# A change to a kernel

A Trainium2 kernel in raw Bass. Each change is traced through the code before it is run; then its result is given, and at the end why.

## The inputs

From the reference program:

~~~python
kernel_name = 'mk_prb_d1_jaxref_r8_0b5f7f'
~~~

The reference program's inputs, by name, type and shape:

~~~text
L0_attn_x: float32 [16, 256, 128]
L0_attn_Wqkv: float32 [128, 384]
L0_attn_bqkv: float32 [384]
L0_attn_Wout: float32 [128, 128]
L0_attn_bout: float32 [128]
L0_attn_omega: float32 [2, 16, 8, 32]
L0_attn_quad_nodes: float32 [2]
L0_attn_quad_weights: float32 [2]
L0_ffn_gamma_x: float32 [128]
L0_ffn_gamma_slot: float32 [128]
L0_ffn_slot_embeds: float32 [8, 64, 128]
L0_ffn_w1: float32 [128, 512]
L0_ffn_w2: float32 [512, 128]
~~~

## The kernel

This version passes the check below. Parts that the changes do not touch are left out, as marked.

~~~python
from contextlib import ExitStack
import concourse.bass as bass
from concourse import mybir
F32 = mybir.dt.float32
F32R = mybir.dt.float32r
F16 = mybir.dt.float16
BF16 = mybir.dt.bfloat16
ALU = mybir.AluOpType
ACT = mybir.ActivationFunctionType
AX_X = mybir.AxisListType.X
B, T, C = 16, 256, 128
HEADS, HD = 16, 8
R, M = 2, 32
GROUPS = HEADS // 4
QUADS = 4
TILES = T // 128
SLOTS = 512
NCH = SLOTS // 128
HID = 512
MCH = HID // 128
LN_EPS = 1e-5
NORM_FLOOR = 1e-24
VAR_FLOOR = NORM_FLOOR * LN_EPS / C
# ... lines 24 to 37 left out
def after(eng, sem, value):
    if isinstance(value, int) and value <= 0:
        return
    eng.wait_ge(sem, value)
def hold(eng, sem, value):
    if isinstance(value, int) and value <= 0:
        return
    eng.wait_ge(sem, value)
    eng.nop(nofuse=True)
def v_col(a):
    return (HD + 1) * (a % 2)
# ... lines 49 to 55 left out
def run_rows(eng, row):
    for u in range(2):
        row((0, u), u == 0, True, True)
    with eng.Fori(1, B // 2 - 1) as i:
        for u in range(2):
            row((i, u), False, True, True)
    for u in range(2):
        row((B // 2 - 1, u), False, u == 0, False)
def build(nc, x, Wqkv, bqkv, Wout, bout, omega, nodes, weights, gamma_x, gamma_slot, slot_embeds,
          w1, w2, out):
    with ExitStack() as ctx:
        def sb(name, shape, dt=F32):
            return ctx.enter_context(nc.sbuf_tensor(name, shape, dt))
        def pb(name, shape):
            return ctx.enter_context(nc.psum_tensor(name, shape, F32))
        def sem(name):
            return ctx.enter_context(nc.semaphore(name))
# ... lines 73 to 75 left out
        wqkv_f = sb("wqkv_f", [128, 384])
        wqkv_hi = sb("wqkv_hi", [128, 384], F32R)
        wqkv_lo = sb("wqkv_lo", [128, 384], F32R)
        w1_f = sb("w1_f", [128, HID])
        w1_hi = sb("w1_hi", [128, HID], F32R)
        w1_lo = sb("w1_lo", [128, HID], F32R)
        w2_sb = sb("w2_sb", [128, MCH, 128])
        wout_sb = sb("wout_sb", [128, 128])
        bqkv_bc = sb("bqkv_bc", [128, 384])
        bout_bc = sb("bout_bc", [128, 128])
        gx_bc = sb("gx_bc", [128, 128])
        gx_col = sb("gx_col", [128, 1])
# ... lines 88 to 93 stand in the diff
        node_c = sb("node_c", [128, 1])
        weight_c = sb("weight_c", [128, 1])
        weight_pos = sb("weight_pos", [128, 1])
        node_b = sb("node_b", [128, R])
        node_b2 = sb("node_b2", [128, R])
        om_scale = sb("om_scale", [128, R])
        coef = sb("coef", [128, 1])
        coef_pos = sb("coef_pos", [128, 1])
        coef_ln = sb("coef_ln", [128, 1])
        f_bias = sb("f_bias", [128, 1])
        f_low = sb("f_low", [128, 1])
        f_high = sb("f_high", [128, 1])
        omega_f = sb("omega_f", [128, GROUPS, 128])
        omega_st = sb("omega_st", [128, GROUPS, 128], F16)
        xin = sb("xin", [128, 2, TILES, C])
        xres = sb("xres", [128, 2, TILES, C])
        bn6 = sb("bn6", [128, TILES, 6])
        mv = sb("mv", [128, TILES, 2])
        small = sb("small", [128, 12, 64])
        junk = sb("junk", [128, NCH, C])
        xg = sb("xg", [128, 2, TILES, C + 1])
# ... lines 115 to 121 left out
        vw = sb("vw", [128, 2, TILES, HEADS, 32])
# ... lines 123 to 128 left out
        attn = sb("attn", [128, TILES, C])
# ... lines 130 to 133 left out
        comb_t = sb("comb_t", [128, NCH, T])
        slot_rs = sb("slot_rs", [128, 2, 2])
        slot_v = sb("slot_v", [128, NCH, 128])
        slot_hi = sb("slot_hi", [128, SLOTS], F32R)
        slot_lo = sb("slot_lo", [128, SLOTS], F32R)
        hid_t = sb("hid_t", [128, MCH, SLOTS])
        proc = sb("proc", [128, NCH, 129])
        comb_rs = sb("comb_rs", [128, TILES])
        ffn_res = sb("ffn_res", [128, 2, TILES, C])
        out_sb = sb("out_sb", [128, 2, TILES, C])
        p_s = pb("p_s", [128, 2, 512])
        p_t = pb("p_t", [128, 2, 512])
        x01 = pb("x01", [128, 2, 512])
        x23 = pb("x23", [128, 2, 512])
        d_qkv = sem("d_qkv")
# ... lines 149 to 154 stand in the diff
        d_bo = sem("d_bo")
        om_zero = sem("om_zero")
        d_x = [sem(f"d_x{u}") for u in range(2)]
        d_out = [sem(f"d_out{u}") for u in range(2)]
        pool_id = sem("pool_id")
        vz_const = sem("vz_const")
        wq_split = sem("wq_split")
        w1_split = sem("w1_split")
        gs_s = sem("gs_s")
        f_in = sem("f_in")
        f_root = sem("f_root")
        f_pos = sem("f_pos")
        f_ln = sem("f_ln")
        f_ok = sem("f_ok")
        om_s = sem("om_s")
        s_zero = sem("s_zero")
        se_ss = sem("se_ss")
        se_cl = sem("se_cl")
        se_a = sem("se_a")
        se_nw = sem("se_nw")
        se_ok = sem("se_ok")
        se_t = sem("se_t")
        se_h = sem("se_h")
# ... lines 178 to 183 left out
        xr_ok = sem("xr_ok")
# ... lines 185 to 238 left out
        prs_ok = sem("prs_ok")
        fi_ok = sem("fi_ok")
        rf_ok = sem("rf_ok")
        o1_ok = sem("o1_ok")
        o2_ok = sem("o2_ok")
        VE, VL, VY, VT, SG, NQ, NM, NL, NY, NT, CS, CT_ = range(12)
        def stacked(a):
            return stack[:, :, :, :, :, a, :].rearrange("p j k g u d -> p (j k g u) d")
        def parted():
            return qk_n[:, :, :].rearrange("p j (h d) -> p (j h) d", d=16)
        def home(b, g):
# ... lines 250 to 259 stand in the diff
                                      omega[r].rearrange("(g q) d m -> q d g m", q=4)[2 * u + h]).then_inc(d_om, 16)
        def squares(eng, b):
            hold(eng, qkvs_ok, count(b, 1, 1))
            eng.tensor_tensor(qk_sq[:, :, :], qkv[:, :, 0:256], qkv[:, :, 0:256], ALU.mult).then_inc(sq_ok, 1)
        def qk_apply(eng, b):
            hold(eng, qk_nw, count(b, 3, 3))
            rn = small[:, NT, :].rearrange("p (j h a) -> p j h a", j=2, a=1).broadcast_to([128, 2, 32, HD])
            eng.tensor_tensor(qk_n[:, :, :].rearrange("p j (h d) -> p j h d", d=HD),
                              qkv[:, :, 0:256].rearrange("p j (h d) -> p j h d", d=HD), rn,
                              ALU.mult).then_inc(qkn_ok, 1)
        def stack_low(eng, b):
            hold(eng, sthi_ok, count(b, 1, 1))
            hold(eng, d_st, count(b, 16, 0))
            hold(eng, qkn_ok, count(b, 1, 1))
            eng.tensor_tensor(stacked(1), parted(), stacked(0), ALU.subtract).then_inc(stlo_ok, 1)
        block = ctx.enter_context(nc.Block())
        @block.sync
        def _(sp):
            def load_x(b, off):
                hold(sp, xg_ok, count(b, 1, -1))
                hold(sp, xr_ok, count(b, 1, -1))
                v = x[bass.ds(off, T), :].rearrange("(a p) c -> p a c", p=64)
                sp.dma_start(xin[0:64, b[1], :, :], v[:, 0:4:3, :]).then_inc(d_x[b[1]], 16)
                sp.dma_start(xin[64:128, b[1], :, :], v[:, 1:3, :]).then_inc(d_x[b[1]], 16)
            def store(b, off):
                hold(sp, o2_ok, count(b, 1, 1))
                v = out[bass.ds(off, T), :].rearrange("(a p) c -> p a c", p=64)
                sp.dma_start(v[:, 0:4:3, :], out_sb[0:64, b[1], :, :]).then_inc(d_out[b[1]], 16)
                sp.dma_start(v[:, 1:3, :], out_sb[64:128, b[1], :, :]).then_inc(d_out[b[1]], 16)
            def turn_stack(b):
                hold(sp, sthi_ok, count(b, 1, 1))
                hold(sp, stlo_ok, count(b, 1, 1))
                hold(sp, stcp_ok, count(b, 1, 1))
                hold(sp, ft_ok, count(b, 4, -4))
                hold(sp, fg_ok, count(b, 4, -4))
                sp.dma_start_transpose(stack_t[:, b[1], :, :, :, :].rearrange("p j k g t -> p (j k g) t"),
                                       stack[:, :, :, :, :, :, :].rearrange("p j k g u a d -> p (j k g u a d)")
                                       ).then_inc(d_st, 16)
            def place(b, k):
                i, u = b
                if isinstance(i, int):
                    return (2 * i + u + k) * T
                return sp.snap(i * (2 * T) + (u + k) * T)
            def spread(dst, src, n):
                return sp.dma_start(dst[:, :], src.rearrange("(a n) -> a n", a=1).broadcast_to([dst.shape[0], n]))
# ... lines 305 to 324 stand in the diff
            turn_stack((0, 0))
            def row(b, first, nxt, nxt2):
                if nxt2:
                    load_x(step(b, 2), place(b, 2))
                if not first:
                    turn_stack(b)
                if not first and not is_row(b, 1):
                    store(step(b, -2), place(b, -2))
            run_rows(sp, row)
            for u in range(2):
                store((B // 2 - 1, u), (B - 2 + u) * T)
            for u in range(2):
                sp.wait_ge(d_out[u], 16 * B)
# ... lines 338 to 343 stand in the diff
            pool.memset(causal[:, :], 1.0).then_inc(pool_id, 1)
            pool.wait_ge(pool_id, 2)
            pool.affine_select(out=ident[:, :], in_=ident[:, :], compare_op=ALU.is_equal, fill=0.0, base=0,
                               pattern=[[-1, 128]], channel_multiplier=1).then_inc(pool_id, 1)
            for o in (0, 256):
                last = pool.affine_select(out=causal[:, o:o + 128], in_=causal[:, o:o + 128], compare_op=ALU.is_ge,
                                          fill=0.0, base=0, pattern=[[1, 128]], channel_multiplier=-1)
            last.then_inc(pool_id, 1)
            pool.wait_ge(pool_id, 4)
            pool.memset(s_sb[:, 0, 0, :], 0.0).then_inc(s_zero, 1)
            pool.wait_ge(s_zero, 1)
            pool.memset(causal[0:64, 320:384], 0.0).then_inc(s_zero, 1)
            pool.memset(causal[64:128, 256:320], 1.0).then_inc(s_zero, 1)
            pool.wait_ge(s_zero, 3)
# ... lines 358 to 364 stand in the diff
                last = pool.memset(vw[:, :, :, QUADS * a:QUADS * a + QUADS, one:one + 1], 1.0)
            last.then_inc(vz_const, 1)
            pool.wait_ge(vz_const, 2)
            def residual(b):
                hold(pool, d_x[b[1]], landed(b, 1))
                hold(pool, o1_ok, count(b, 1, -1))
                pool.tensor_tensor(xres[:, b[1], :, :], xin[:, b[1], :, :],
                                   bout_bc[:, :].rearrange("p (a c) -> p a c", a=1).broadcast_to([128, TILES, C]),
                                   ALU.add).then_inc(xr_ok, 1)
            def place_v(b):
                hold(pool, qkvs_ok, count(b, 1, 1))
                hold(pool, cx_ok, count(b, 4, -4))
                for a in range(4):
                    heads = slice(QUADS * a, QUADS * a + QUADS)
                    c = 256 + 32 * a
                    last = pool.tensor_copy(vw[:, b[1], :, heads, v_col(a):v_col(a) + HD],
                                            qkv[:, :, c:c + 32].rearrange("p j (h d) -> p j h d", d=HD))
                last.then_inc(v_ok, 1)
            def mask_pair(b, p):
                hold(pool, ev_ok, count(b, 2, p - 5))
                v = s_sb[:, p, :, :].rearrange("p k (a t) -> p k a t", t=128)[:, :, 0:3:2, :]
                m = causal[:, :].rearrange("p (k a t) -> p k a t", k=1, t=128)[:, :, 0:3:2, :].broadcast_to(
                    [128, 2, 2, 128])
                pool.tensor_tensor(v, v, m, ALU.mult).then_inc(mb_ok, 1)
            def mask_b(b, p):
                hold(pool, eb_ok, count(b, 6, p + 1))
# ... lines 391 to 405 stand in the diff
                    mask_pair(bp, 6)
                    mask_pair(bp, 7)
                if nxt:
                    residual(b1)
                    squares(pool, b1)
                mask_b(b, 0)
                mask_b(b, 1)
                if nxt:
                    qk_apply(pool, b1)
                    stack_low(pool, b1)
                    place_v(b1)
# ... lines 417 to 420 left out
            run_rows(pool, row)
# ... lines 422 to 424 left out
            pool.tensor_tensor(v, v, m, ALU.mult).then_inc(mb_ok, 1)
        @block.scalar
        def _(act):
            def ln_exp(src, log, y, w, done, got):
                nc.scalar.activation(small[:, log, 0:w], small[:, src, 0:w], ACT.Ln).then_inc(done, 1)
                after(act, done, got)
                nc.scalar.activation(small[:, y, 0:w], small[:, log, 0:w], ACT.Exp, scale=-0.5).then_inc(done, 1)
# ... lines 432 to 434 left out
            def xt_high(b):
                after(act, tr_ok, count(b, 1, 1))
                src = p_t if is_row(b, 1) else x01
                nc.scalar.activation(xt_hi[:, b[1], :], src[:, 0, 0:T], ACT.Copy).then_inc(xth_ok, 1)
            def qk_root(b):
                after(act, red_ok, count(b, 2, 2))
                ln_exp(NM, NL, NY, 64, qk_a, count(b, 2, 1))
            def stack_high(b):
                after(act, qkn_ok, count(b, 1, 1))
                after(act, d_st, count(b, 16, 0))
                nc.scalar.activation(stacked(0), parted(), ACT.Copy).then_inc(sthi_ok, 1)
            def feature_exp(b, p):
                after(act, cl_ok, count(b, 8, p + 1))
                after(act, sb_ok, count(b, 8, p - 3))
                nc.scalar.activation(feat[:, p % 4, :], arg[:, p % 4, :], ACT.Exp, bias=f_bias[:, 0:1]).then_inc(fe_ok, 1)
            def evac_b(b, p):
                after(act, sb_ok, count(b, 8, p + 1))
                after(act, cx_ok, count(b, 4, p // 2 - 3))
                nc.scalar.activation(s_sb[:, p, 1, :], (p_s, p_t)[p % 2][:, 1, 0:384], ACT.Copy).then_inc(eb_ok, 1)
            def evac_pair(b, p):
# ... lines 455 to 457 left out
                nc.scalar.activation(s_sb[:, p, :, :], (p_s, p_t)[p % 2][:, :, 0:384], ACT.Copy).then_inc(ev_ok, 1)
            def ctx_copy(b, g):
                after(act, cx_ok, count(b, 4, 2 * g + 2))
                after(act, ct_ok, count(b, 1, 0))
                nc.scalar.activation(ctx_sb[:, g, :].rearrange("p (j t) -> p j t", j=TILES), home(b, g)[:, :, 384:512],
                                     ACT.Copy).then_inc(cs_ok, 1)
            def attn_copy(b):
                after(act, ab_ok, count(b, 1, 1))
                after(act, wo_ok, count(b, 1, 0))
                nc.scalar.activation(attn_t[:, :], x23[:, 1, 0:T], ACT.Copy).then_inc(as_ok, 1)
            def dispatch_exp(b):
                for j in range(TILES):
                    after(act, shd_ok, count(b, 2, j + 1))
                    nc.scalar.activation(disp[:, j, :], x01[:, j, :], ACT.Exp).then_inc(ed_ok, 1)
            def combine_exp(b):
                after(act, shc_ok, count(b, 1, 1))
                nc.scalar.activation(comb_t[:, :, :], x23[:, :, :], ACT.Exp).then_inc(ec_ok, 1)
            def slots_high(b):
                after(act, slt_ok, count(b, 1, 1))
                nc.scalar.activation(slot_hi[:, :], x01[:, 0, :], ACT.Copy).then_inc(slh_ok, 1)
            def gelu(b, half):
                after(act, hd_ok, count(b, 2, half + 1))
                nc.scalar.activation(hid_t[:, 2 * half:2 * half + 2, :], (x01, x23)[half][:, :, :],
                                     ACT.Gelu).then_inc(ge_ok, 1)
            def proc_copy(b, h):
                after(act, pr_ok, count(b, 2, h + 1))
                nc.scalar.activation(proc[:, 2 * h:2 * h + 2, 0:C],
                                     x01[:, h, 0:256].rearrange("p (c d) -> p c d", d=C), ACT.Copy).then_inc(prs_ok, 1)
            def spread(dst, src, n):
# ... lines 487 to 519 stand in the diff
                b1, b2, bp = step(b, 1), step(b, 2), step(b, -1)
                if first:
                    xt_high(b1)
                else:
                    evac_pair(bp, 6)
                    evac_pair(bp, 7)
                    ctx_copy(bp, 0)
                dispatch_exp(b)
                combine_exp(b)
                feature_exp(b, 0)
                feature_exp(b, 1)
                if nxt2:
# ... lines 532 to 537 left out
                if not first:
                    ctx_copy(bp, 1)
                if nxt:
                    qk_root(b1)
# ... lines 542 to 552 left out
                if not first:
# ... lines 554 to 561 left out
            run_rows(act, row)
# ... lines 563 to 565 left out
            nc.scalar.activation(s_sb[:, 6, 1, :], p_s[:, 1, 0:384], ACT.Copy).then_inc(te_ok, 1)
# ... lines 567 to 569 left out
        def _(dve):
            def newton(src, y, t, w, done, base, extra):
                ys, ts = small[:, y, 0:w], small[:, t, 0:w]
                nc.vector.scalar_tensor_tensor(ts, ys, -0.5, ys, ALU.mult, ALU.mult).then_inc(done, 1)
                after(dve, done, count(base, 3, extra - 2))
                nc.vector.tensor_tensor(ts, ts, small[:, src, 0:w], ALU.mult).then_inc(done, 1)
                after(dve, done, count(base, 3, extra - 1))
                nc.vector.scalar_tensor_tensor(ts, ts, 1.5, ys, ALU.add, ALU.mult).then_inc(done, 1)
                after(dve, done, count(base, 3, extra))
            def ln_stats(b):
                after(dve, d_x[b[1]], landed(b, 1))
                for j in range(TILES):
                    last = nc.vector.bn_stats(bn6[:, j, :], xin[:, b[1], j, :])
                last.then_inc(ln_s, 1)
                hold(dve, ln_s, count(b, 3, 1))
                for j in range(TILES):
                    last = nc.vector.bn_aggr(mv[:, j, :], bn6[:, j, :])
                last.then_inc(ln_s, 1)
                after(dve, ln_s, count(b, 3, 2))
                nc.vector.tensor_scalar(small[:, VE, 0:2], mv[:, :, 1], LN_EPS, None, ALU.add)
                nc.vector.tensor_scalar(small[:, VE, 2:4], mv[:, :, 1], VAR_FLOOR, None, ALU.max).then_inc(ln_s, 1)
            def ln_apply(b):
# ... lines 592 to 595 left out
                for j in range(TILES):
                    last = nc.vector.tensor_scalar(xg[:, b[1], j, 0:C], xin[:, b[1], j, :], mv[:, j, 0:1],
                                                   small[:, VT, 2 + j:3 + j], ALU.subtract, ALU.mult)
                last.then_inc(xg_ok, 1)
                for j in range(TILES):
                    last = nc.vector.tensor_scalar(small[:, SG, j:j + 1], small[:, VT, j:j + 1],
                                                   small[:, VE, 2 + j:3 + j], small[:, VT, 2 + j:3 + j],
                                                   ALU.mult, ALU.mult)
                last.then_inc(sg_ok, 1)
            def xt_low(b):
                after(dve, xth_ok, count(b, 1, 1))
                src = p_t if is_row(b, 1) else x01
                nc.vector.tensor_tensor(xt_lo[:, b[1], :], src[:, 0, 0:T], xt_hi[:, b[1], :].bitcast(F32),
                                        ALU.subtract).then_inc(xtl_ok, 1)
            def qkv_bias(b):
                after(dve, sg_ok, count(b, 1, 1))
                after(dve, v_ok, count(b, 1, 0))
                after(dve, qkn_ok, count(b, 1, 0))
                for j in range(TILES):
                    after(dve, qkv_ok, count(b, 2, j + 1))
                    last = nc.vector.scalar_tensor_tensor(qkv[:, j, :], x23[:, j, 0:384], small[:, SG, j:j + 1],
                                                          bqkv_bc[:, :], ALU.mult, ALU.add)
                last.then_inc(qkvs_ok, 1)
            def qk_norms(b):
                after(dve, sq_ok, count(b, 1, 1))
                nc.vector.tensor_reduce(small[:, NQ, :], qk_sq[:, :, :].rearrange("p j (h d) -> p (j h) d", d=HD),
                                        AX_X, ALU.add).then_inc(red_ok, 1)
                after(dve, red_ok, count(b, 2, 1))
                nc.vector.tensor_scalar(small[:, NM, :], small[:, NQ, :], NORM_FLOOR, None,
                                        ALU.max).then_inc(red_ok, 1)
            def qk_newton(b):
                after(dve, qk_a, count(b, 2, 2))
                after(dve, red_ok, count(b, 2, 2))
                newton(NM, NY, NT, 64, qk_nw, b, 3)
# ... lines 630 to 636 left out
            def evac_a(b, p):
                after(dve, sa_ok, count(b, 8, p + 1))
                after(dve, cx_ok, count(b, 4, p // 2 - 3))
                nc.vector.tensor_tensor(s_sb[:, p, 0, :], (p_s, p_t)[p % 2][:, 0, 0:384], causal[:, :],
                                        ALU.mult).then_inc(ea_ok, 1)
            def ctx_norm(b):
                after(dve, ct_ok, count(b, 1, 1))
                t = x23[:, 0, :].rearrange("p (g j q r) -> p g j q r", g=2, j=TILES, q=QUADS)
                for j in range(TILES):
                    last = nc.vector.tensor_scalar(
                        den[:, j, :].rearrange("p (g k q) -> p g q k", g=2, q=QUADS),
                        t[:, :, j, :, HD:HD + 10:9], DEN_FLOOR, None, ALU.max)
                last.then_inc(dn_ok, 1)
# ... lines 650 to 653 left out
                for a in range(4):
                    rows = t[:, a // 2, :, :, v_col(a):v_col(a) + HD]
                    rn = rden[:, :, QUADS * a:QUADS * a + QUADS].rearrange("p j (q d) -> p j q d", d=1).broadcast_to(
                        [128, TILES, QUADS, HD])
                    last = nc.vector.tensor_tensor(
                        attn[:, :, 32 * a:32 * a + 32].rearrange("p j (q d) -> p j q d", d=HD), rows, rn, ALU.mult)
                last.then_inc(at_ok, 1)
            def token_maxima(b):
                after(dve, lt_ok, count(b, 2, 0))
                for j in range(TILES):
                    after(dve, lg_ok, count(b, 2, j + 1))
                    nc.vector.tensor_scalar(log_sb[:, j, :], x01[:, j, :], 1.0, LOWEST, ALU.mult, ALU.max,
                                            accum_out=maxima[:, 4 + j:5 + j]).then_inc(lc_ok, 1)
# ... lines 667 to 674 left out
            def slots_norm(b, half):
                after(dve, sl_ok, count(b, 2, half + 1))
                v = x01[:, half, 0:258].rearrange("p (c d) -> p c d", d=129)
                nc.vector.reciprocal(slot_rs[:, half, :], v[:, :, C]).then_inc(slr_ok, 1)
                after(dve, slr_ok, count(b, 2, half + 1))
                rs = slot_rs[:, half, :].rearrange("p (c d) -> p c d", d=1).broadcast_to([128, 2, C])
                nc.vector.tensor_tensor(slot_v[:, 2 * half:2 * half + 2, :], v[:, :, 0:C], rs,
                                        ALU.mult).then_inc(slv_ok, 1)
            def slots_low(b):
                after(dve, slh_ok, count(b, 1, 1))
                nc.vector.tensor_tensor(slot_lo[:, :], x01[:, 0, :], slot_hi[:, :].bitcast(F32),
                                        ALU.subtract).then_inc(sll_ok, 1)
            def add_experts(b):
                after(dve, fi_ok, count(b, 1, 1))
                v = x23[:, 0, 0:258].rearrange("p (j d) -> p j d", d=129)
                nc.vector.reciprocal(comb_rs[:, :], v[:, :, C]).then_inc(rf_ok, 1)
                after(dve, rf_ok, count(b, 1, 1))
                after(dve, xr_ok, count(b, 1, 1))
                for j in range(TILES):
                    last = nc.vector.scalar_tensor_tensor(ffn_res[:, b[1], j, :], v[:, j, 0:C], comb_rs[:, j:j + 1],
                                                          xres[:, b[1], j, :], ALU.mult, ALU.add)
                last.then_inc(o1_ok, 1)
            def add_attention(b):
                after(dve, wo_ok, count(b, 1, 1))
                after(dve, o1_ok, count(b, 1, 1))
                after(dve, d_out[b[1]], landed(b, 0))
                nc.vector.tensor_tensor(out_sb[:, b[1], :, :],
# ... lines 702 to 707 stand in the diff
            nc.vector.tensor_copy(wqkv_hi[:, :], wqkv_f[:, :]).then_inc(wq_split, 1)
            dve.wait_ge(wq_split, 1)
# ... lines 710 to 736 stand in the diff
            dve.wait_ge(se_nw, 1)
# ... lines 738 to 761 stand in the diff
                token_maxima(b)
                if first:
                    xt_low(b1)
                slot_maxima(b)
                if nxt2:
                    ln_stats(b2)
                clip(b, 0)
                clip(b, 1)
                clip(b, 2)
                slots_norm(b, 0)
                slots_norm(b, 1)
                clip(b, 3)
# ... lines 774 to 785 stand in the diff
                    qk_norms(b1)
                    qk_newton(b1)
                if nxt2:
                    ln_apply(b2)
                if nxt:
                    stack_again(b1)
                evac_a(b, 2)
                evac_a(b, 3)
                if not first:
                    ctx_norm(bp)
                clip(b, 4)
# ... lines 797 to 802 left out
                if not first:
# ... lines 804 to 806 left out
            run_rows(dve, row)
            last_row = (B // 2 - 1, 1)
            for p, u, done in ((6, 0, sa_ok), (7, 0, sa_ok), (7, 1, sb_ok)):
                dve.wait_ge(done, 8 * (B - 1) + p + 1)
                nc.vector.tensor_tensor(s_sb[:, p, u, :], (p_s, p_t)[p % 2][:, u, 0:384], causal[:, :],
                                        ALU.mult).then_inc(tl_ok, 1)
# ... lines 813 to 815 left out
        def _(pe):
            def three(dst, a_hi, a_lo, w_hi, w_lo, start, stop):
                for i, (a, w) in enumerate(((a_hi, w_hi), (a_hi, w_lo), (a_lo, w_hi))):
                    mm = nc.tensor.matmul(dst, a, w, start=start and i == 0, stop=stop and i == 2,
                                          skip_group_check=True)
                return mm
            def transposes(b):
                after(pe, xg_ok, count(b, 1, 1))
                after(pe, prs_ok, count(b, 2, -3))
                dst = p_t if is_row(b, 1) else x01
                for j in range(TILES):
                    mm = nc.tensor.transpose(dst[:, 0, 128 * j:128 * j + 128], xg[:, b[1], j, 0:C], ident[:, :])
# ... lines 828 to 836 left out
            def project(b, g):
# ... lines 838 to 849 left out
                for u, done in enumerate((ft_ok, fg_ok)):
                    rows = slice(64 * u, 64 * u + 64)
                    nc.tensor.matmul((p_s, p_t)[g % 2][:, u, :], omega_st[rows, g, :],
                                     stack_t[rows, b[1], :, :, g, :].rearrange("p j k t -> p k j t"), start=True,
                                     stop=True).then_inc(done, 1)
            def scores(b, p):
# ... lines 856 to 861 left out
                dst = (p_s, p_t)[p % 2]
                for keys, rows, lo, hi, o in BLOCKS:
                    for u, done in enumerate((sa_ok, sb_ok)):
                        f = feat[64 * u:64 * u + 64, p % 4, :]
                        mm = nc.tensor.matmul(dst[rows:rows + 64, u, o:o + hi - lo], f[:, T + keys:T + keys + 64],
# ... lines 867 to 869 left out
            def context(b, a):
                dst = home(b, a // 2)
                for kt, j in ((0, 0), (0, 1), (1, 1)):
                    for q in range(QUADS):
                        p = 2 * a + q // 2
                        o = 128 * (kt + j)
                        mm = nc.tensor.matmul(dst[32 * q:32 * q + 32, j, 384:512], vw[:, b[1], kt, QUADS * a + q, :],
# ... lines 877 to 879 left out
            def lump_low(b, last):
# ... lines 881 to 883 left out
                if last:
# ... lines 885 to 889 left out
            def lump_high(b, nxt, last):
                after(pe, ea_ok, count(b, 6, 6))
                if last:
# ... lines 893 to 926 left out
            def logits_tokens(b, nxt):
# ... lines 928 to 935 left out
                for j in range(TILES):
                    sl = slice(128 * j, 128 * j + 128)
                    three(x01[:, j, :], hi[:, sl], lo[:, sl], se_hi[:, :], se_lo[:, :], True, False).then_inc(lg_ok, 1)
            def logits_turned(b):
                after(pe, lc_ok, count(b, 2, 2))
                for c in range(NCH):
# ... lines 942 to 950 left out
            def shift(b):
                after(pe, mx_ok, count(b, 2, 2))
                for j in range(TILES):
                    for c in range(NCH):
                        mm = nc.tensor.matmul(x01[:, j, 128 * c:128 * c + 128],
                                              maxima[:, c:c + 1].broadcast_to([128, 128]), neg_ident[:, :],
                                              start=False, stop=True, skip_group_check=True)
                    mm.then_inc(shd_ok, 1)
                ni = neg_ident[:, :].rearrange("p (a t) -> p a t", a=1).broadcast_to([128, 2, 128])
                for h in range(2):
                    for j in range(TILES):
                        v = x23[:, h, :].rearrange("p (c t) -> p c t", c=2)[:, :, 128 * j:128 * j + 128]
                        mm = nc.tensor.matmul(v, maxima[:, 4 + j:5 + j].broadcast_to([128, 128]), ni,
                                              start=False, stop=True, skip_group_check=True)
                mm.then_inc(shc_ok, 1)
            def slot_sums(b, half):
                after(pe, ed_ok, count(b, 2, 2))
                for c in (2 * half, 2 * half + 1):
                    for j in range(TILES):
                        mm = nc.tensor.matmul(x01[:, half, 129 * (c % 2):129 * (c % 2) + 129],
# ... lines 971 to 973 left out
            def slots_transposed(b):
                after(pe, slv_ok, count(b, 2, 2))
                for c in range(NCH):
                    mm = nc.tensor.transpose(x01[:, 0, 128 * c:128 * c + 128], slot_v[:, c, :], ident[:, :])
                mm.then_inc(slt_ok, 1)
            def hidden(b, first, half):
# ... lines 980 to 982 left out
                elif not first:
# ... lines 984 to 986 left out
                for m in (2 * half, 2 * half + 1):
                    sl = slice(128 * m, 128 * m + 128)
                    mm = three((x01, x23)[half][:, m % 2, :], w1_hi[:, sl], w1_lo[:, sl], slot_hi[:, :],
                               slot_lo[:, :], True, True)
                mm.then_inc(hd_ok, 1)
            def processed_low(b):
                after(pe, ge_ok, count(b, 2, 1))
                for m in (0, 1):
                    for c in range(NCH):
                        o = 128 * (c % 2)
                        nc.tensor.matmul(x01[:, c // 2, o:o + 128], hid_t[:, m, 128 * c:128 * c + 128],
                                         w2_sb[:, m, :], start=(m == 0 and c % 2 == 0), stop=False,
                                         skip_group_check=True)
            def processed_high(b):
                after(pe, ge_ok, count(b, 2, 2))
                for c in range(NCH):
                    o = 128 * (c % 2)
                    for m in (2, 3):
                        mm = nc.tensor.matmul(x01[:, c // 2, o:o + 128], hid_t[:, m, 128 * c:128 * c + 128],
# ... lines 1006 to 1008 left out
            def combine(b):
                after(pe, ec_ok, count(b, 1, 1))
                after(pe, at_ok, count(b, 1, 0))
                for c in range(NCH):
                    if c % 2 == 0:
                        after(pe, prs_ok, count(b, 2, c // 2 + 1))
                    for j in range(TILES):
                        mm = nc.tensor.matmul(x23[:, 0, 129 * j:129 * j + 129], comb_t[:, c, 128 * j:128 * j + 128],
                                              proc[:, c, :], start=(c == 0 and j == 0), stop=(c == NCH - 1),
                                              skip_group_check=True)
                mm.then_inc(fi_ok, 1)
            b0 = (0, 0)
            pe.wait_ge(pool_id, 5)
            pe.wait_ge(s_zero, 1)
            for u in range(2):
                nc.tensor.matmul(p_s[:, u, 0:384], ident[:, :], s_sb[:, 0, 0, :], start=True, stop=True)
            transposes(b0)
            pe.wait_ge(wq_split, 2)
            qkv_product(b0)
            pe.wait_ge(se_ok, 1)
# ... lines 1029 to 1035 stand in the diff
                b1, b2, bp = step(b, 1), step(b, 2), step(b, -1)
                if first:
                    pe.wait_ge(se_h, 1)
                    pe.wait_ge(se_l, 1)
                logits_tokens(b, nxt)
                if first:
                    transposes(b1)
                else:
                    scores(bp, 6)
                    scores(bp, 7)
                logits_turned(b)
                if not first:
# ... lines 1048 to 1054 stand in the diff
                slot_sums(b, 1)
                if nxt:
                    qkv_product(b1)
                slots_transposed(b)
                scores(b, 0)
                scores(b, 1)
# ... lines 1061 to 1067 stand in the diff
                scores(b, 2)
                scores(b, 3)
                processed_low(b)
                if not first:
                    ctx_transposed(bp)
                project(b, 2)
                project(b, 3)
                processed_high(b)
                if not first:
                    attn_back(bp)
                combine(b)
                if not first:
# ... lines 1080 to 1084 left out
            run_rows(pe, row)
# ... lines 1086 to 1096 left out
def kernel(**inputs):
# ... lines 1098 to 1102 left out
    shapes = {'L0_attn_x': (B * T, C), 'L0_ffn_slot_embeds': (SLOTS, C)}
# ... lines 1104 to 1110 left out
    args.append(nc.dram_tensor("out_0_dram", (B * T, C), _mybir.dt.float32, kind="ExternalOutput").ap())
    build(nc, *args)
    r = _run(nc, [arrays], core_ids=[0])
    return r.results[0]["out_0_dram"].reshape(B, T, C)
~~~

## The check

Each version is built for the chip and then run in the instruction-level simulator with its race detector on. The run must end, and the outputs must be finite and agree with the reference within bounds. A version can fail by a data race, a semaphore race, a deadlock, NaN or inf, wrong values, a read of memory that it has not written, or a refusal by the build. The simulator fills memory that was never written with NaN and refuses most reads of bytes that still belong to an earlier tile. The race detector takes semaphore waits and drains, with what follows from them, as order. Queue order serves between TensorE's matmuls and transposes, except in the row-tile case below; on another engine it does not order a compute instruction's write after an earlier compute instruction's read, whatever the distance. It also counts as data races, when nothing orders them, two engines on one PSUM bank and 32-partition quadrant, reads included; two matmuls from different row tiles of one tiling mode into one bank and quadrant; and two Pool instructions in which different Q7 cores both read or both write the same 16 partitions, the cores being counted from each operand's start partition. A wait on an engine's compute instruction covers its earlier compute instructions. Most reads of SBUF or PSUM bytes last written under another tensor's name are refused, padding included.

## Change 1, to the kernel above

~~~diff
--- before.py
+++ after.py
@@ -88,6 +88,7 @@
         gs_bc = sb("gs_bc", [128, 128])
         gs_rt = sb("gs_rt", [128, 128])
         se_rows = sb("se_rows", [128, NCH, 128])
+        se_g = sb("se_g", [128, NCH, 128])
         se_n = sb("se_n", [128, NCH, 128])
         se_hi = sb("se_hi", [128, SLOTS], F32R)
         se_lo = sb("se_lo", [128, SLOTS], F32R)
@@ -149,6 +150,10 @@
         d_rows = sem("d_rows")
         d_feat = sem("d_feat")
         d_om = sem("d_om")
+        d_dup = sem("d_dup")
+        d_gs = sem("d_gs")
+        d_col = sem("d_col")
+        se_gs = sem("se_gs")
         d_se = sem("d_se")
         d_w1 = sem("d_w1")
         d_late = sem("d_late")
@@ -250,10 +255,10 @@
             if g == 1:
                 return x23
             return x01 if is_row(b, B - 1) else p_s
-        def load_omega(eng, a):
+        def load_omega(eng):
             for u in range(2):
                 for h in range(2):
-                    row = 64 * u + 16 * a + HD * h
+                    row = 64 * u + HD * h
                     for r in range(R):
                         col = 64 * h + 32 * r
                         eng.dma_start(omega_f[row:row + HD, :, col:col + 32],
@@ -305,20 +310,19 @@
             first = x[0:T, :].rearrange("(a p) c -> p a c", p=64)
             sp.dma_start(xin[0:64, 0, :, :], first[:, 0:4:3, :]).then_inc(d_x[0], 16)
             sp.dma_start(wqkv_f[:, :], Wqkv).then_inc(d_qkv, 16)
-            spread(node_b, nodes, R).then_inc(d_feat, 16)
-            for dst, src in ((node_c, nodes), (weight_c, weights)):
-                for h in range(2):
-                    sp.dma_start(dst[64 * h:64 * h + 64, :],
-                                  src.rearrange("(r m n) -> r m n", m=1, n=1).broadcast_to([R, M, 1])
-                                  ).then_inc(d_feat, 16)
+            sp.dma_start(se_rows[:, :, :], slot_embeds.rearrange("(c p) d -> p c d", p=128)).then_inc(d_se, 16)
+            spread(gs_bc, gamma_slot, C).then_inc(d_gs, 16)
+            spread(gx_bc, gamma_x, C).then_inc(d_gs, 16)
             sp.wait_ge(om_zero, 1)
-            load_omega(sp, 0)
-            load_omega(sp, 1)
-            sp.dma_start(se_rows[:, :, :], slot_embeds.rearrange("(c p) d -> p c d", p=128)).then_inc(d_se, 16)
-            spread(gs_bc, gamma_slot, C).then_inc(d_se, 16)
+            load_omega(sp)
             load_x((0, 1), T)
+            sp.wait_ge(d_om, 16 * 8)
+            for u in range(2):
+                o = 64 * u
+                sp.dma_start(omega_f[o + 16:o + 32, :, :], omega_f[o:o + 16, :, :]).then_inc(d_dup, 16)
+            spread(bout_bc, bout, C).then_inc(d_bo, 16)
             sp.dma_start(w1_f[:, :], w1).then_inc(d_w1, 16)
-            spread(bout_bc, bout, C).then_inc(d_bo, 16)
+            sp.dma_start(gx_col[:, :], gamma_x.rearrange("(a n) -> a n", n=1)).then_inc(d_w1, 16)
             sp.dma_start(w2_sb[:, :, :], w2.rearrange("(c p) d -> p c d", p=128)).then_inc(d_late, 16)
             sp.dma_start(wout_sb[:, :], Wout).then_inc(d_late, 16)
             sp.wait_ge(st_zero, 1)
@@ -338,6 +342,11 @@
         LATE = 2
         @block.gpsimd
         def _(pool):
+            for dst, src in ((node_c, nodes), (weight_c, weights)):
+                for h in range(2):
+                    pool.dma_start(dst[64 * h:64 * h + 64, :],
+                                   src.rearrange("(r m n) -> r m n", m=1, n=1).broadcast_to([R, M, 1])
+                                   ).then_inc(d_col, 16)
             pool.memset(omega_f[:, :, :], 0.0).then_inc(om_zero, 1)
             pool.memset(stack[:, :, :, :, :, 3, :].rearrange("p j k g u d -> p (j k g u) d"), 0.0).then_inc(st_zero, 1)
             pool.memset(ident[:, :], 1.0).then_inc(pool_id, 1)
@@ -358,7 +367,6 @@
             pool.tensor_scalar(neg_ident[:, :], ident[:, :], -1.0, None, ALU.mult).then_inc(pool_id, 1)
             pool.memset(xg[:, :, :, C:C + 1], 1.0)
             pool.memset(proc[:, :, C:C + 1], 1.0)
-            pool.memset(vw[:, :, :, :, :], 0.0).then_inc(vz_const, 1)
             pool.wait_ge(vz_const, 1)
             for a in range(4):
                 one = v_col(a) + HD
@@ -391,15 +399,35 @@
                 v = s_sb[:, p, 1, :].rearrange("p (a t) -> p a t", t=128)[:, 0:3:2, :]
                 m = causal[:, :].rearrange("p (a t) -> p a t", t=128)[:, 0:3:2, :]
                 pool.tensor_tensor(v, v, m, ALU.mult).then_inc(mb_ok, 1)
-            pool.wait_ge(d_om, 16 * 16)
+            pool.wait_ge(gs_s, 1)
+            pool.wait_ge(d_se, 16)
+            pool.tensor_tensor(se_g[:, :, :], se_rows[:, :, :],
+                               gs_rt[:, :].rearrange("p (a c) -> p a c", a=1).broadcast_to([128, NCH, C]),
+                               ALU.mult).then_inc(se_gs, 1)
+            pool.wait_ge(d_om, 16 * 8)
+            pool.wait_ge(d_dup, 32)
             pool.wait_ge(f_root, 1)
             for r in range(R):
                 v = omega_f[:, :, :].rearrange("p g (h r m) -> p (g h) r m", h=2, r=R)[:, :, r, :]
                 last = pool.tensor_scalar(v, v, om_scale[:, r:r + 1], None, ALU.mult)
             last.then_inc(om_s, 1)
-            place_v((0, 0))
+            pool.wait_ge(om_s, 1)
+            pool.tensor_copy(omega_st[:, :, :], omega_f[:, :, :]).then_inc(om_s, 1)
+            pool.wait_ge(om_s, 2)
+            for u in range(2):
+                o = 64 * u
+                pool.tensor_tensor(omega_st[o + 32:o + 48, :, :], omega_f[o:o + 16, :, :],
+                                   omega_st[o:o + 16, :, :], ALU.subtract).then_inc(om_s, 1)
+            pool.wait_ge(om_s, 4)
             pool.wait_ge(d_bo, 16)
             residual((0, 0))
+            place_v((0, 0))
+            pool.wait_ge(d_w1, 32)
+            pool.tensor_scalar(w1_f[:, :], w1_f[:, :], gx_col[:, 0:1], None, ALU.mult).then_inc(w1_split, 1)
+            pool.wait_ge(w1_split, 1)
+            pool.tensor_copy(w1_hi[:, :], w1_f[:, :]).then_inc(w1_split, 1)
+            pool.wait_ge(w1_split, 2)
+            pool.tensor_tensor(w1_lo[:, :], w1_f[:, :], w1_hi[:, :].bitcast(F32), ALU.subtract).then_inc(w1_split, 1)
             def row(b, first, nxt, nxt2):
                 b1, bp = step(b, 1), step(b, -1)
                 if not first:
@@ -487,33 +515,32 @@
                 return act.dma_start(dst[:, :], src.rearrange("(a n) -> a n", a=1).broadcast_to([dst.shape[0], n]))
             first = x[0:T, :].rearrange("(a p) c -> p a c", p=64)
             act.dma_start(xin[64:128, 0, :, :], first[:, 1:3, :]).then_inc(d_x[0], 16)
-            spread(gx_bc, gamma_x, C).then_inc(d_rows, 16)
-            act.dma_start(gx_col[:, :], gamma_x.rearrange("(a n) -> a n", n=1)).then_inc(d_w1, 16)
             spread(bqkv_bc, bqkv, 3 * C).then_inc(d_rows, 16)
+            spread(node_b, nodes, R).then_inc(d_feat, 16)
             b0, b1 = (0, 0), (0, 1)
             nc.scalar.preload_act_table_set(LN_EXP)
             ln_root(b0)
             xt_high(b0)
+            act.wait_ge(d_se, 16)
+            for c in range(NCH):
+                last = nc.scalar.activation(junk[:, c, :], se_rows[:, c, :], ACT.Square,
+                                            accum_out=small[:, CS, c:c + 1])
+            last.then_inc(se_ss, 1)
+            act.wait_ge(se_cl, 1)
+            nc.scalar.activation(small[:, CT_, 4:8], small[:, CT_, 0:4], ACT.Ln).then_inc(se_a, 1)
+            act.wait_ge(se_a, 1)
+            nc.scalar.activation(small[:, CT_, 8:12], small[:, CT_, 4:8], ACT.Exp, scale=-0.5).then_inc(se_a, 1)
             act.wait_ge(f_in, 1)
             nc.scalar.activation(om_scale[:, :], node_b2[:, :], ACT.Sqrt)
             nc.scalar.activation(coef[:, :], weight_pos[:, :], ACT.Sqrt).then_inc(f_root, 1)
             nc.scalar.preload_act_table_set(LN_EXP)
+            qk_root(b0)
             act.wait_ge(f_pos, 1)
             nc.scalar.activation(coef_ln[:, :], coef_pos[:, :], ACT.Ln).then_inc(f_ln, 1)
-            act.wait_ge(d_se, 32)
-            for c in range(NCH):
-                last = nc.scalar.activation(junk[:, c, :], se_rows[:, c, :], ACT.Square,
-                                            accum_out=small[:, CS, c:c + 1])
-            last.then_inc(se_ss, 1)
-            qk_root(b0)
-            act.wait_ge(se_cl, 1)
-            nc.scalar.activation(small[:, CT_, 4:8], small[:, CT_, 0:4], ACT.Ln).then_inc(se_a, 1)
-            act.wait_ge(se_a, 1)
-            nc.scalar.activation(small[:, CT_, 8:12], small[:, CT_, 4:8], ACT.Exp, scale=-0.5).then_inc(se_a, 1)
+            act.wait_ge(se_t, 1)
+            nc.scalar.activation(se_hi[:, :], x01[:, 1, :], ACT.Copy).then_inc(se_h, 1)
             stack_high(b0)
             nc.scalar.activation(stacked(2), parted(), ACT.Copy).then_inc(stcp_ok, 1)
-            act.wait_ge(se_t, 1)
-            nc.scalar.activation(se_hi[:, :], x01[:, 1, :], ACT.Copy).then_inc(se_h, 1)
             ln_root(b1)
             act.wait_ge(f_ok, 1)
             def row(b, first, nxt, nxt2):
@@ -702,6 +729,7 @@
                                         x23[:, 1, 256:512].rearrange("p (j c) -> p j c", j=2), ffn_res[:, b[1], :, :],
                                         ALU.add).then_inc(o2_ok, 1)
             b0, b1 = (0, 0), (0, 1)
+            nc.vector.memset(vw[:, :, :, :, :], 0.0).then_inc(vz_const, 1)
             ln_stats(b0)
             ln_apply(b0)
             dve.wait_ge(d_qkv, 16)
@@ -710,27 +738,17 @@
             nc.vector.tensor_tensor(wqkv_lo[:, :], wqkv_f[:, :], wqkv_hi[:, :].bitcast(F32),
                                     ALU.subtract).then_inc(wq_split, 1)
             xt_low(b0)
-            dve.wait_ge(d_feat, 16 * 5)
+            dve.wait_ge(d_gs, 32)
+            nc.vector.scalar_tensor_tensor(gs_rt[:, :], gs_bc[:, :], float(C) ** 0.5, gx_bc[:, :], ALU.mult,
+                                           ALU.mult).then_inc(gs_s, 1)
+            dve.wait_ge(se_ss, 1)
+            nc.vector.tensor_scalar(small[:, CT_, 0:4], small[:, CS, 0:4], NORM_FLOOR, None, ALU.max).then_inc(se_cl, 1)
+            dve.wait_ge(d_feat, 16)
+            dve.wait_ge(d_col, 16 * 4)
             nc.vector.tensor_scalar(node_b2[:, :], node_b[:, :], 0.0, 2.0, ALU.max, ALU.mult)
             nc.vector.tensor_scalar(weight_pos[:, :], weight_c[:, :], 0.0, 1.0 / M, ALU.max, ALU.mult).then_inc(f_in, 1)
             nc.vector.tensor_scalar(f_low[:, :], node_c[:, :], -CLIP, None, ALU.add)
             nc.vector.tensor_scalar(f_high[:, :], node_c[:, :], CLIP, None, ALU.add)
-            dve.wait_ge(d_rows, 32)
-            qkv_bias(b0)
-            dve.wait_ge(f_root, 1)
-            nc.vector.tensor_scalar(coef_pos[:, :], coef[:, :], 1e-30, None, ALU.max).then_inc(f_pos, 1)
-            squares(dve, b0)
-            qk_norms(b0)
-            dve.wait_ge(d_se, 32)
-            nc.vector.scalar_tensor_tensor(gs_rt[:, :], gs_bc[:, :], float(C) ** 0.5, gx_bc[:, :], ALU.mult,
-                                           ALU.mult).then_inc(gs_s, 1)
-            dve.wait_ge(se_ss, 1)
-            nc.vector.tensor_scalar(small[:, CT_, 0:4], small[:, CS, 0:4], NORM_FLOOR, None, ALU.max).then_inc(se_cl, 1)
-            qk_newton(b0)
-            qk_apply(dve, b0)
-            dve.wait_ge(om_s, 1)
-            nc.vector.tensor_copy(omega_st[:, :, :], omega_f[:, :, :]).then_inc(om_s, 1)
-            stack_low(dve, b0)
             dve.wait_ge(se_a, 2)
             ys, ts = small[:, CT_, 8:12], small[:, CT_, 12:16]
             nc.vector.scalar_tensor_tensor(ts, ys, -0.5, ys, ALU.mult, ALU.mult).then_inc(se_nw, 1)
@@ -738,24 +756,26 @@
             nc.vector.tensor_tensor(ts, ts, small[:, CT_, 0:4], ALU.mult).then_inc(se_nw, 1)
             dve.wait_ge(se_nw, 2)
             nc.vector.scalar_tensor_tensor(ts, ts, 1.5, ys, ALU.add, ALU.mult).then_inc(se_nw, 1)
+            dve.wait_ge(d_rows, 16)
+            qkv_bias(b0)
+            squares(dve, b0)
+            qk_norms(b0)
             dve.wait_ge(se_nw, 3)
-            dve.wait_ge(gs_s, 1)
-            for c in range(NCH):
-                last = nc.vector.scalar_tensor_tensor(se_n[:, c, :], se_rows[:, c, :], small[:, CT_, 12 + c:13 + c],
-                                                      gs_rt[:, :], ALU.mult, ALU.mult)
-            last.then_inc(se_ok, 1)
+            dve.wait_ge(se_gs, 1)
+            nc.vector.tensor_tensor(se_n[:, :, :], se_g[:, :, :],
+                                    small[:, CT_, 12:16].rearrange("p (c a) -> p c a", a=1).broadcast_to([128, NCH, C]),
+                                    ALU.mult).then_inc(se_ok, 1)
+            dve.wait_ge(f_root, 1)
+            nc.vector.tensor_scalar(coef_pos[:, :], coef[:, :], 1e-30, None, ALU.max).then_inc(f_pos, 1)
+            qk_newton(b0)
+            qk_apply(dve, b0)
             ln_stats(b1)
-            dve.wait_ge(om_s, 2)
-            for u in range(2):
-                o = 64 * u
-                last = nc.vector.tensor_tensor(omega_st[o + 32:o + 48, :, :], omega_f[o:o + 16, :, :],
-                                               omega_st[o:o + 16, :, :], ALU.subtract)
-            last.then_inc(om_s, 1)
-            dve.wait_ge(f_ln, 1)
-            nc.vector.tensor_tensor(f_bias[:, :], coef_ln[:, :], node_c[:, :], ALU.subtract).then_inc(f_ok, 1)
             dve.wait_ge(se_h, 1)
             nc.vector.tensor_tensor(se_lo[:, :], x01[:, 1, :], se_hi[:, :].bitcast(F32),
                                     ALU.subtract).then_inc(se_l, 1)
+            stack_low(dve, b0)
+            dve.wait_ge(f_ln, 1)
+            nc.vector.tensor_tensor(f_bias[:, :], coef_ln[:, :], node_c[:, :], ALU.subtract).then_inc(f_ok, 1)
             ln_apply(b1)
             def row(b, first, nxt, nxt2):
                 b1, b2, bp = step(b, 1), step(b, 2), step(b, -1)
@@ -774,12 +794,6 @@
                 if nxt:
                     qkv_bias(b1)
                 slots_low(b)
-                if first:
-                    dve.wait_ge(d_w1, 32)
-                    nc.vector.tensor_scalar(w1_hi[:, :], w1_f[:, :], gx_col[:, 0:1], None, ALU.mult).then_inc(w1_split, 1)
-                    dve.wait_ge(w1_split, 1)
-                    nc.vector.scalar_tensor_tensor(w1_lo[:, :], w1_f[:, :], gx_col[:, 0:1], w1_hi[:, :].bitcast(F32),
-                                                   ALU.mult, ALU.subtract).then_inc(w1_split, 1)
                 evac_a(b, 0)
                 evac_a(b, 1)
                 if nxt:
@@ -1029,7 +1043,7 @@
             for c in range(NCH):
                 mm = nc.tensor.transpose(x01[:, 1, 128 * c:128 * c + 128], se_n[:, c, :], ident[:, :])
             mm.then_inc(se_t, 1)
-            for u in (0, 1, 0, 1):
+            for u in range(2):
                 nc.tensor.matmul(p_s[:, u, 0:384], ident[:, :], s_sb[:, 0, 0, :], start=True, stop=True)
             pe.wait_ge(vz_const, 2)
             def row(b, first, nxt, nxt2):
@@ -1048,7 +1062,7 @@
                     lump_low(bp, False)
                 shift(b)
                 if first:
-                    pe.wait_ge(om_s, 3)
+                    pe.wait_ge(om_s, 4)
                 project(b, 0)
                 project(b, 1)
                 slot_sums(b, 0)
@@ -1061,7 +1075,7 @@
                 if not first:
                     lump_high(bp, nxt, False)
                 if first:
-                    pe.wait_ge(w1_split, 2)
+                    pe.wait_ge(w1_split, 3)
                     pe.wait_ge(d_late, 16 * LATE)
                 hidden(b, first, 0)
                 hidden(b, first, 1)
~~~

### Trace

1. The hunks in order.
 - `se_g` added (2 KiB per partition), and semaphores `d_dup`, `d_gs`, `d_col`, `se_gs`.
 - `load_omega` loses its `a` argument.
 - SP reorders its loads, adds two SBUF-to-SBUF copies and takes over `gx_bc` and `gx_col`.
 - Pool takes four column loads, drops the `vw` memset, and gains `se_g`, the whole `omega_st` build and the `w1` split; `residual` moves ahead of `place_v`.
 - ACT issues `node_b` and reorders its setup.
 - DVE takes the `vw` memset, reorders its setup and loses the omega and `w1` work.
 - PE has two warm-up matmuls instead of four after the `se_n` transposes and waits `om_s` 4 and `w1_split` 3.

2. Omega loads. `load_omega` runs u, h, r, so 2·2·2 = 8 DMAs and `d_om` = 128. Rows are 64u + 8h, so 0..15 and 64..79. SP waits `om_zero` 1 first, so the zero memset is done. `sp.wait_ge(d_om, 16 * 8)` is the full total, so all eight have landed before the copies of rows o..o+15 to o+16..o+31. The Trainium skill's DMA page says only the full increment shows landing, and that one queue does not order a DMA that reads what an earlier DMA wrote; both copies count to `d_dup` 32. Pool waits 128 and 32 before its in-place scaling, which covers the copies' reads and writes.

3. Do the rows still match `stack`? The stack's a index holds high, low, copy of high and zero. Omega rows 0..15 and 16..31 hold the high part after `tensor_copy`, rows 32..47 the low part, and rows 48..63 the zeros of the memset. This is the earlier layout.

4. The `omega_st` build on Pool. Its two scalings write disjoint r columns and give `om_s` 1; the copy waits for 1 and gives 2; the subtractions wait for 2 and give 3 and 4. Could Q7 cores collide? The copy writes partitions 32..47 by core 2, while the subtraction with u = 0 writes them by core 0; partitions 64..79 are read by core 4 in the copy and by core 0 in the subtraction with u = 1. The skill's GPSIMD page says consecutive Pool instructions are no barrier. `pool.wait_ge(om_s, 2)` orders both pairs. The two subtractions read 0..15 and 64..79 and write 32..47 and 96..111, without overlap. `pool.wait_ge(om_s, 4)` separates them from `residual`. PE waits 4. Only Pool increments `om_s`, and the old DVE waits on it are gone.

5. `om_scale` reaches Pool through `f_root`, incremented by the `coef` activation behind it on ACT; a wait on an engine's compute instruction covers its earlier compute instructions.

6. `vw`. The DVE memset gives `vz_const` 1, and Pool waits for 1 before its ones-column memsets, whose last gives 2. Can two increments meet one wait in either order? Pool's increment follows its own wait for 1, so the order is fixed. The ones columns of `xg` and `proc` precede the last increment on Pool, and PE's `vz_const` 2 wait covers them.

7. Load semaphores.
 - `d_se`: `se_rows` only, 16; ACT and Pool wait 16.
 - `d_gs`: `gs_bc` and `gx_bc`, 32; DVE waits 32.
 - `d_rows`: `bqkv_bc` only, 16; DVE waits 16 before `qkv_bias`. `gx_bc` has moved to `d_gs`, and its printed reader `gs_rt` comes after that.
 - `d_feat`: 16 for `node_b`. `d_col`: 2·2 DMAs, 64. DVE waits both before `node_b2`, `weight_pos`, `f_low` and `f_high`.
 - `d_w1`: `w1_f` and `gx_col`, 32; Pool waits 32. `d_late` stays 32.
 The column loads from Pool are plain fp32 copies, allowed on SWDGE.

8. `se_g`. Pool waits `gs_s` and `d_se` and writes all of [128, 4, 128]. DVE waits `se_nw` 3 and `se_gs` 1, and multiplies by columns 12..15 of `CT_`. The product rows·gs_rt·norm equals the earlier one up to rounding. Every byte is written under its own name.

9. `w1`. Scaling in place gives 1, the F32R copy gives 2 after a wait, and the subtraction gives 3 after a wait; each reads whole 128-partition tiles at start 0, so the cores match. PE waits 3. Pool touches only SBUF in all the new work.

10. Is there a cycle in the reordered prologue?
 - DVE: `xt_low` needs ACT's `xt_high` and PE's transposes, which need `pool_id` 5, free of new waits. `gs_s` follows from `d_gs`. `se_ss` needs ACT's squares, which need `d_se`.
 - `f_in` follows; ACT's `se_a` needs only `se_cl`. DVE's `se_a` 2 is therefore met, then `qkv_bias` needs PE's product, issued before PE waits `se_ok`.
 - `se_gs` needs Pool, which waits only `gs_s` and `d_se` there. `f_root` comes from ACT before `qk_root`; `qk_root` needs `red_ok` 2, already issued by `qk_norms`.
 - ACT's `f_pos` is given by DVE before `qk_newton`. `se_t` needs `se_ok`, already issued. DVE's `se_h` wait is met by ACT before `stack_high`, and `stack_low` then finds `sthi_ok` because `qk_apply` was earlier.
 - Pool's `place_v((0, 0))` needs `qkvs_ok` 1, with no dependency on Pool beyond `se_gs`. SP's `d_om` wait needs only its own loads.
 The chain ends without a loop.

11. Own-queue hazards on moved DVE code. `ln_stats(b1)` overwrites `mv` and `VE` after `ln_apply(b0)` read them. `qkv_bias` waits `sg_ok` 1 and `qk_norms` waits `red_ok`, both DVE increments after those reads. `f_low` and `f_high` are covered by the `se_nw` waits that follow. `bn6` is covered by the earlier `ln_s` 2 wait.

12. PSUM. `se_n` transposes go to x01 bank 1; ACT reads it, `se_h` orders DVE's read, and PE's `se_l` wait precedes `logits_tokens`. The row 0 `xt` copies use bank 0. Warm-ups write `p_s`, used only by PE there. Removing two of them drops no wait.

13. SBUF grows by 2 KiB; the printed names show no closeness to the limit, though a full total cannot be formed. Four more semaphores join roughly a hundred, against the 256 on the core, of which some are reserved.

14. Forecast: no fault survives. The riskiest new access is the Pool subtraction writing `omega_st[o + 32:o + 48]` by a different core than the copy, and `pool.wait_ge(om_s, 2)` closes it. What remains is the unseen lines and the builder's view of Pool's shifted operand and F32R copy. The version should pass.

Verdict before the run: it passes the check (chance of passing: 85 in 100).

### Result

The version passed the check. It also gave the right result on a Trainium2 chip.

## Why change 1 passed

A near version failed with a data race:

~~~text
RaceCondition: Serialization hazard (Pool instruction with Q7 core 0 reading SBUF partitions 64-79 then Pool instruction with Q7 core 4 reading SBUF partitions 64-79): the earlier instruction is Pool instruction #32 and engine Pool is only synchronized with Pool instructions through #30 when the current instruction issues; two Q7 cores both reading, or both writing, the same 16 SBUF partitions at the same time can corrupt data and hang the Pool engine (seen on trn2 hardware). Make the Pool engine wait for the earlier instruction's completion before it issues the current one.
Earlier instruction:
[cut]
~~~

From that version to this one:

~~~diff
--- before.py
+++ after.py
@@ -417,7 +417,7 @@
             for u in range(2):
                 o = 64 * u
-                last = pool.tensor_tensor(omega_st[o + 32:o + 48, :, :], omega_f[o:o + 16, :, :],
-                                          omega_st[o:o + 16, :, :], ALU.subtract)
-            last.then_inc(om_s, 1)
+                pool.tensor_tensor(omega_st[o + 32:o + 48, :, :], omega_f[o:o + 16, :, :],
+                                   omega_st[o:o + 16, :, :], ALU.subtract).then_inc(om_s, 1)
+            pool.wait_ge(om_s, 4)
             pool.wait_ge(d_bo, 16)
             residual((0, 0))
@@ -1063,5 +1063,5 @@
                 shift(b)
                 if first:
-                    pe.wait_ge(om_s, 3)
+                    pe.wait_ge(om_s, 4)
                 project(b, 0)
                 project(b, 1)
~~~

The weak point is where Pool leaves the omega work for `residual((0, 0))`. The subtraction with u = 1 reads `omega_f[o:o + 16, :, :]` at o = 64. Cores are counted from the operand's start partition (a rule of the check), so core 0 reads partitions 64-79. `residual` reads `xin` and `bout_bc` from partition 0, so core 4 reads partitions 64-79. The GPSIMD page says consecutive Pool instructions are no barrier between cores, so a completion wait must separate them.

Here each subtraction carries `.then_inc(om_s, 1)`, taking `om_s` from 2 to 3 and 4, and `pool.wait_ge(om_s, 4)` stands before `residual`. `pe.wait_ge(om_s, 4)` follows the new total.

The near version had one `last.then_inc(om_s, 1)` and no Pool wait on `om_s` after it. Its message gives core 0 and then core 4 reading partitions 64-79, with Pool synchronized only through #30. Likely #30 is the copy covered by `pool.wait_ge(om_s, 2)`, #32 the u = 1 subtraction and the later instruction `residual`; the names are cut. `pool.wait_ge(d_bo, 16)` only orders a DMA.

The trace in hindsight. The forecast was right. Step 4 decided it: it counted cores from the start partition and named `pool.wait_ge(om_s, 4)` as what separates the subtractions from `residual`, though it spelled out the core 4 and core 0 reads of 64-79 only for the copy and the subtraction, not for `residual`.

Step 10 is false in "with no dependency on Pool beyond `se_gs`". DVE issues `qkv_bias(b0)` before `dve.wait_ge(se_gs, 1)`, so `qkvs_ok` does not need `se_gs`; it needs Pool's `pool_id` 5 through PE's transposes, and the four `d_col` loads, 64 in all. Pool issues both earlier, so there is still no cycle.

Step 13's "roughly a hundred" semaphores rested on left-out lines. The pass settles step 14's doubt about the shifted operand and the F32R copy.

To carry over. When partition-offset work moves onto Pool, count Q7 cores from each operand's start partition and check for a completion wait on both sides, including before the next full-height Pool instruction on unrelated tensors.
